# A change to a kernel

A Trainium2 kernel in raw Bass. Each change is traced through the code before it is run; then its result is given, and at the end why.

## The inputs

The reference program's inputs, by name, type and shape:

~~~text
x: float32 [16, 256, 128]
ctx_1024: float32 [16, 1601, 128]
mask_BxS2_if1: int32 [16, 1601]
g_xattn: float32 [1]
g_ffn: float32 [1]
L0_xattn_Wq: float32 [128, 128]
L0_xattn_Wk: float32 [128, 128]
L0_xattn_Wv: float32 [128, 128]
L0_xattn_Wo: float32 [128, 128]
L0_ffn_Wr: float32 [128, 8]
L0_ffn_br: float32 [8]
L0_ffn_W1: float32 [8, 128, 128]
L0_ffn_b1: float32 [8, 128]
L0_ffn_W2: float32 [8, 128, 128]
L0_ffn_b2: float32 [8, 128]
~~~

## The kernel

This version passes the check below. Parts that the changes do not touch are left out, as marked.

~~~python
from contextlib import ExitStack
import concourse.bass as bass
from concourse import mybir
ALU = mybir.AluOpType
ACT = mybir.ActivationFunctionType
AX_X = mybir.AxisListType.X
F32 = mybir.dt.float32
BF16 = mybir.dt.bfloat16
I32 = mybir.dt.int32
P = 128
NEG = -1e30
MAX_FLOOR = -1e29
# ... lines 13 to 19 left out
        self.par = k % 2
# ... lines 21 to 24 left out
    def count(self, per, done):
        return self.i * (2 * per) + (self.k * per + done)
    def landed(self, dmas):
        return self.i * (16 * dmas) + (self.k // 2 + 1) * 16 * dmas
def wait(eng, sem, value):
    if not (isinstance(value, int) and value <= 0):
        eng.wait_ge(sem, value)
# ... lines 32 to 37 left out
    def __init__(self, eng, sem, batch, per, start=0):
        self.eng, self.sem, self.batch, self.per, self.n = eng, sem, batch, per, start
# ... lines 40 to 45 left out
def build(nc, x, ctx, ctx_t, mask, g_xattn, g_ffn, wq_t, wk_t, wv_t, wo_t, wr, br, w1, b1, w2, b2, out):
    B, L, D = x.shape
# ... lines 48 to 53 left out
    NQ = L // P
# ... lines 55 to 60 left out
    TROWS = SROWS + 3
    VW = 32
    HW = 16
    RW = 2 * D + 2
# ... lines 65 to 76 left out
    with ExitStack() as stack:
# ... lines 78 to 85 left out
        ident = sb("ident", [P, P])
# ... lines 87 to 91 left out
        wq_s, wk_s, wv_s, wo_s = (sb(n, [P, D]) for n in ("wq_s", "wk_s", "wv_s", "wo_s"))
# ... lines 93 to 98 left out
        mean_w = sb("mean_w", [P, 1])
        zero = sb("zero", [P, 1])
        filler = sb("filler", [P, RW])
        mask_s = sb("mask_s", [B, L], I32)
        kb_s = sb("kb_s", [B, L], BF16)
        mask0 = sb("mask0", [1, B], I32)
        no_key = sb("no_key", [1, B])
        any_dead = sb("any_dead", [1, 1], I32)
        ctx_sum = sb("ctx_sum", [P, B, D])
        ctx_all = sb("ctx_all", [P, FULL + 1, D])
        csum_t = sb("csum_t", [P, B])
        vmean = sb("vmean", [B, D])
# ... lines 111 to 121 left out
        xn = sb("xn", [P, NQ, D])
        xn_t = sb("xn_t", [P, L])
# ... lines 124 to 140 left out
        cx_t = sb("cx_t", [P, L])
        rows = sb("rows", [P, 2, NQ, RW])
        lnb_st = sb("lnb_st", [P, NQ, 6])
        lnb_mv = sb("lnb_mv", [P, NQ, 2])
        lnb_ve = sb("lnb_ve", [P, NQ])
        lnb_rs = sb("lnb_rs", [P, NQ])
        lnb_nb = sb("lnb_nb", [P, NQ])
        x2n = sb("x2n", [P, NQ, D])
        x2n_t = sb("x2n_t", [P, L])
# ... lines 150 to 180 left out
        ma = ps("ma", [P, 512])
        mb = ps("mb", [P, 512])
        mc = ps("mc", [P, 512])
        mc_b = mc[:, :].bitcast(BF16)
        ei_bank, eh_bank, eo_bank = s_ps, t_ps, [ma, mb]
# ... lines 186 to 193 left out
        const_ready = sem("const_ready")
# ... lines 195 to 205 left out
        csum_sb = sem("ctx_sum_copied")
        vmean_ps = sem("value_mean_made")
        vmean_sb = sem("value_mean_copied")
# ... lines 209 to 217 left out
        xn_ready = sem("xn_ready")
        xt_ps = sem("xt_turned")
        xt_sb = sem("xt_copied")
        qk_ps = sem("qk_made")
        qk_sb = sem("qk_parts_made")
# ... lines 223 to 225 left out
        v_sb = sem("v_copied")
# ... lines 227 to 230 left out
        m_sb = sem("m_copied")
# ... lines 232 to 236 left out
        o_copied = sem("o_copied")
# ... lines 238 to 240 left out
        cx_ps = sem("cx_turned")
        cx_sb = sem("cx_copied")
        at_ps = sem("attn_made")
        x2_ready = sem("x2_ready")
        x2_out = sems("x2_out")
        lnb = sem("lnb_steps")
        lnb_pow = sem("lnb_pow")
        x2n_ready = sem("x2n_ready")
        x2t_ps = sem("x2t_turned")
        x2t_sb = sem("x2t_copied")
        lg_ps = sem("logits_made")
        rt = sem("route_steps")
        e_ready = sem("exp_ready")
        cum_ps = sem("counts_made")
        gs = sem("gate_steps")
        gated = sem("gated_rows")
        rs = sem("row_steps")
# ... lines 258 to 274 left out
        def ticks(eng, tick, between=None, after_first=None):
            def run(i, k):
                t = Batch(i, k)
                known = isinstance(i, int)
                on = [not known or 0 <= k - n < B for n in (-2, -1, 0, 1, 2, 3, 4)]
# ... lines 280 to 289 left out
            for k in range(LAST, B + 4):
# ... lines 291 to 305 left out
        def _(sp):
# ... lines 307 to 311 left out
            def weights():
                for w_s, w in ((wq_s, wq_t), (wk_s, wk_t), (wv_s, wv_t), (wo_s, wo_t), (wr_s, wr)):
# ... lines 314 to 318 left out
            def tick(batches, on):
                p, a, b, c, d, e, f = batches
                in_p, in_a, in_b, in_c, in_d, in_e, in_f = on
                def stack_half(hf):
                    wait_apart(sp, t_made, a.minus(2).count(LOADS, (hf + 1) * LOADS // 2), sp_passed)
                    if isinstance(a.i, int) and a.k < 2:
# ... lines 325 to 331 left out
                if in_p:
                    wait_apart(sp, xn_ready, p.minus(2).count(2, 2), sp_passed)
# ... lines 334 to 338 left out
                if in_c:
                    wait_apart(sp, x2_ready, c.minus(2).count(1, 1), sp_passed)
# ... lines 341 to 343 left out
                    if isinstance(c.i, int) and c.k == 0:
                        sp.wait_ge(vmean_sb, 1)
                        sp.dma_start(vm_dram, vmean[:, :]).then_inc(vmean_out, 16)
# ... lines 347 to 349 left out
                    wait_apart(sp, m_sb, c.count(2, 2), sp_passed)
                    sp.dma_start(qk[c.par][SROWS:TROWS, 8:16, 0:L], m3_t[:, 1, :]).then_inc(m_in[1][c.par], 16)
                if in_a:
                    wait_apart(sp, qk_sb, a.count(3, 3), sp_passed)
# ... lines 354 to 365 left out
                if in_b:
                    wait_apart(sp, m_sb, b.count(2, 1), sp_passed)
                    sp.dma_start(qk[b.par][SROWS:TROWS, 0:8, 0:L], m3_t[:, 0, :]).then_inc(m_in[0][b.par], 16)
                if in_d:
                    wait_apart(sp, x2_ready, d.count(1, 1), sp_passed)
                    sp.dma_start(out_t[bass.ds(d.num(), 1)].rearrange("o p j d -> p (o j) d"),
                                 rows[:, d.par, :, D:2 * D]).then_inc(x2_out[d.par], 16)
                if in_a:
                    stack_half(1)
                if isinstance(b.i, int) and -1 <= b.k < FILLS - 1:
# ... lines 376 to 400 left out
            for par in range(2):
                wait_apart(sp, sent[par], Batch(0, B - 2 + par).landed(NQ), sp_passed)
            def expert(e):
                first = isinstance(e.i, int) and e.k < 2
# ... lines 405 to 415 left out
        def _(pool):
            pool.memset(ident[:, :], 0.0).then_inc(const_base, 1)
# ... lines 418 to 422 left out
            for m, one in ((ident, 1.0), (ident_b, 1.0), (minus_b, -1.0)):
                pool.affine_select(out=m[:, :], in_=m[:, :], compare_op=ALU.not_equal, fill=one, base=0,
                                   pattern=[[-1, P]], channel_multiplier=1).then_inc(const_ready, 1)
            pool.affine_select(out=causal[:, :], in_=causal[:, :], compare_op=ALU.is_ge, fill=NEG, base=0,
                               pattern=[[-1, P]], channel_multiplier=1).then_inc(const_ready, 1)
            pool.affine_select(out=tri[:, :], in_=tri[:, :], compare_op=ALU.is_ge, fill=0.0, base=0,
                               pattern=[[1, P]], channel_multiplier=-1).then_inc(const_ready, 1)
# ... lines 430 to 432 left out
            pool.iota(token[:, :], [[P, NQ]], base=0, channel_multiplier=1,
                      allow_small_or_imprecise_dtypes=True).then_inc(const_ready, 1)
            def set_up():
# ... lines 436 to 443 left out
                pool.memset(ctx_sum[:, :, :], 0.0).then_inc(const_base, 1)
# ... lines 445 to 448 left out
                with pool.If(found):
                    with pool.Fori(0, B) as i:
# ... lines 451 to 455 left out
                        for n in range(FULL + 1):
                            one = ctx_sum[:, bass.ds(i, 1), :]
# ... lines 458 to 460 left out
            def tick(batches, on):
                p, a, b, c, d, e, f = batches
                in_p, in_a, in_b, in_c, in_d, in_e, in_f = on
                def mask_far(quad):
                    if in_c:
# ... lines 466 to 469 left out
                def mask_near(quad):
                    if in_c:
# ... lines 472 to 475 left out
                def dispatch(j):
                    if in_f:
                        if j == 0:
                            wait_apart(pool, gated, f.count(2, 2), pool_passed)
                            wait_apart(pool, rs, f.count(8, 8), pool_passed)
                        pool.indirect_dma_start(
                            out=rows_dram, out_offset=bass.IndirectOffsetOnAxis(ap=slot_i[:, f.par, j:j + 1], axis=0),
                            in_=rows[:, f.par, j, :], in_offset=None, bounds_check=N - 1, oob_is_err=False,
                        ).then_inc(sent[f.par], 16)
                if in_e:
                    pool.wait_ge(lnb, e.count(6, 5))
                    pool.tensor_tensor(lnb_rs[:, :], lnb_ve[:, :], half[:, :], ALU.pow).then_inc(lnb_pow, 1)
# ... lines 488 to 492 left out
                if in_p:
# ... lines 494 to 500 left out
                if in_e and isinstance(e.i, int) and e.k == 0:
                    pool.wait_ge(fill_out, 16 * FILLS)
            ticks(pool, tick, after_first=set_up)
            for par in range(2):
                pool.wait_ge(x2_out[par], Batch(0, B - 2 + par).landed(1))
                pool.wait_ge(sent[par], Batch(0, B - 2 + par).landed(NQ))
# ... lines 507 to 515 left out
                pool.wait_ge(eo_out[par], Batch(0, E - 2 + par).landed(CC))
        @block.scalar
        def _(act):
            act.wait_ge(g_in, 32)
            act.activation(tg[:, :], gates[:, :], ACT.Tanh).then_inc(tg_ready, 1)
            def means():
                act.wait_ge(csum_ps, 1)
                act.activation(csum_t[:, :], mb[:, 0:B], ACT.Copy).then_inc(csum_sb, 1)
                act.wait_ge(vmean_ps, 1)
                act.activation(vmean[:, :], mb[0:B, 0:D], ACT.Copy).then_inc(vmean_sb, 1)
            def tick(batches, on):
                p, a, b, c, d, e, f = batches
                in_p, in_a, in_b, in_c, in_d, in_e, in_f = on
                def exp(i):
                    if in_c:
                        quad = i // 3
                        if i % 3 == 0:
                            wait(act, pv, c.count(QUADS, quad - 1))
                        act.wait_ge(t_made, c.count(LOADS, i + 1))
                        act.activation(pt[:, quad % 2, 512 * (i % 3):512 * (i % 3) + 512], t_ps[i % 2][:, :], ACT.Exp,
                                       scale=SCALE).then_inc(t_exp, 1)
                def qk_part(n):
                    if in_a:
                        act.wait_ge(qk_ps, a.count(3, n + 1))
                        if n == 0:
                            wait(act, parts_out[a.par], a.minus(2).landed(5))
                        act.activation(parts[:, a.par, n, :], mb[:, :], ACT.Copy).then_inc(qk_sb, 1)
                def max_rows(bt, hf):
                    act.wait_ge(m_ps, bt.count(2, hf + 1))
                    wait(act, m_in[hf][1 - bt.par], bt.minus(1).landed(1))
                    act.activation(m3_t[:, hf, :], mc_b[0:24, 0:L], ACT.Copy).then_inc(m_sb, 1)
# ... lines 547 to 562 stand in the diff
                    if isinstance(b.i, int) and b.k == 0:
                        act.wait_ge(v_ones, 4)
                    for j in range(NQ):
                        for sub in range(2):
                            dst = v_aug[:, b.par, j, :, :].rearrange("p (n s) w -> p n s w", s=2)[:, :, sub,
# ... lines 568 to 573 stand in the diff
                if in_e:
                    act.wait_ge(lnb, e.count(6, 6))
                    wait(act, x2t_ps, e.count(1, 0))
                    wait(act, gated, e.count(2, 0))
                    for j in range(NQ):
                        act.activation(x2n[:, j, :], rows[:, e.par, j, D:2 * D], ACT.Identity, bias=lnb_nb[:, j:j + 1],
# ... lines 580 to 602 stand in the diff
                    wait(act, xt_ps, p.count(1, 0))
                    for j in range(NQ):
# ... lines 605 to 610 stand in the diff
                    for j in range(NQ):
                        act.activation(rows[:, e.par, j, 0:D], x2n[:, j, :], ACT.Identity, bias=zero[:, :],
                                       scale=gate[:, j:j + 1]).then_inc(gated, 1)
                exp(11)
# ... lines 615 to 621 left out
            def expert(e):
                if not (isinstance(e.i, int) and e.k == 0):
# ... lines 624 to 626 left out
                act.activation(e_in_t[:, e.par, :], ei_bank[e.par][:, :], ACT.Copy).then_inc(ei_sb, 1)
# ... lines 628 to 630 left out
        def _(dve):
# ... lines 632 to 634 left out
            dve.memset(mean_w[:, :], 1.0 / LK).then_inc(vconst, 1)
# ... lines 636 to 643 left out
            def tick(batches, on):
                p, a, b, c, d, e, f = batches
                in_p, in_a, in_b, in_c, in_d, in_e, in_f = on
                def reduce_max(i):
                    if in_b:
                        dve.wait_ge(s_made, b.count(LOADS, i + 1))
                        hs = heads(i // 3)
                        v = s_ps[i % 2][:, :]
                        if i % 3 < 2:
                            lo = hs[2 * (i % 3)]
                            o, v = max_far[:, lo:lo + 3:2, :], v.rearrange("p (h s k) -> p h s k", s=2, k=P)
                        else:
                            o, v = max_near[:, hs[0]:hs[0] + 7:2], v.rearrange("p (h k) -> p h k", k=P)
                        dve.tensor_reduce(o, v, AX_X, ALU.max).then_inc(s_max, 1)
                class SplitMax:
                    def __init__(self, bt, hf):
                        self.ch, self.bt, self.hf = Steps(dve, mch, bt, 15, 8 * hf), bt, hf
                        self.h8 = slice(8 * hf, 8 * hf + 8)
                        self.m = m3[:, hf, :, :, :]
                    def largest(self):
                        dve.wait_ge(s_max, self.bt.count(LOADS, (self.hf + 1) * LOADS // 2))
                        wait(dve, mch, self.bt.count(15, 8 * self.hf))
                        self.ch.did(dve.tensor_tensor(max_tmp[:, :], max_far[:, self.h8, 0], max_far[:, self.h8, 1],
                                                      ALU.max))
                    def negate(self):
                        self.ch.settle()
                        self.ch.did(dve.tensor_scalar(neg_max[:, 1, :], max_tmp[:, :], MAX_FLOOR, -1.0,
                                                      ALU.max, ALU.mult))
                        self.ch.did(dve.tensor_scalar(neg_max[:, 0, :], max_near[:, self.h8], MAX_FLOOR, -1.0,
                                                      ALU.max, ALU.mult))
                    def hi(self):
                        self.ch.settle()
                        wait(dve, m_ps, self.bt.minus(1).count(2, self.hf + 1))
                        self.ch.did(dve.tensor_copy(self.m[:, :, 0, :], neg_max[:, :, :]))
                    def rest(self):
                        self.ch.settle()
                        self.ch.did(dve.tensor_tensor(neg_res[:, :, :], neg_max[:, :, :], self.m[:, :, 0, :],
                                                      ALU.subtract))
                    def mid(self):
                        self.ch.settle()
                        self.ch.did(dve.tensor_copy(self.m[:, :, 1, :], neg_res[:, :, :]))
                    def lo(self):
                        self.ch.settle()
                        self.ch.did(dve.tensor_tensor(self.m[:, :, 2, :], neg_res[:, :, :], self.m[:, :, 1, :],
                                                      ALU.subtract))
                    def find_dead(self):
                        wait(dve, cxf, self.bt.minus(2).count(2, 2))
                        self.ch.did(dve.tensor_scalar(dead[:, self.bt.par, :, :], neg_max[:, :, 0:1], DEAD_AT, None,
                                                      ALU.is_ge))
                class Norm:
                    def __init__(self, sem, bt, mv, ve, rstd, nb, powd):
                        self.ch, self.bt, self.powd = Steps(dve, sem, bt, 6), bt, powd
# ... lines 696 to 701 stand in the diff
                        self.ch.n = NQ
                        wait_apart(dve, self.ch.sem, self.bt.count(6, NQ), dve_passed)
                        for j in range(NQ):
                            self.ch.did(dve.bn_aggr(self.mv[:, j, :], stats[:, j, :]))
                    def variance(self, readers):
                        wait(dve, readers, self.bt.count(2, 0))
                        self.ch.settle()
                        self.ch.did(dve.tensor_scalar(self.ve[:, :], self.mv[:, :, 1], EPS, None, ALU.add))
                    def offset(self):
                        dve.wait_ge(self.powd, self.bt.count(1, 1))
                        self.ch.did(dve.scalar_tensor_tensor(out=self.nb[:, :], in0=self.mv[:, :, 0], scalar=-1.0,
                                                             in1=self.rstd[:, :], op0=ALU.mult, op1=ALU.mult))
                if in_b:
                    max_0 = SplitMax(b, 0)
# ... lines 716 to 722 stand in the diff
                gate_steps = Steps(dve, gs, e, 5)
                place = Steps(dve, rs, f, 8, 2)
                o_view = ma[:, :].rearrange("p (j h w) -> p j h w", j=NQ, w=HW)
                def o_sums():
# ... lines 727 to 737 left out
                def o_fixed():
                    cx.settle()
                    dve.wait_ge(res_got[d.par], d.landed(2))
                    wait(dve, cx_ps, d.count(1, 0))
# ... lines 742 to 746 left out
                def residual():
                    dve.wait_ge(at_ps, d.count(1, 1))
                    dve.wait_ge(res_got[d.par], d.landed(2))
                    if isinstance(d.i, int) and d.k == 0:
# ... lines 751 to 753 left out
                    dve.scalar_tensor_tensor(out=rows[:, d.par, :, D:2 * D],
                                             in0=ma[:, 0:L].rearrange("p (j d) -> p j d", d=D),
                                             scalar=tg[:, 0:1], in1=x_res[:, d.par, :, :], op0=ALU.mult,
                                             op1=ALU.add).then_inc(x2_ready, 1)
                def logits():
                    dve.wait_ge(lg_ps, e.count(1, 1))
                    if isinstance(e.i, int) and e.k == 0:
                        dve.wait_ge(w_in, 96)
                        dve.wait_ge(const_base, 5 + 2 * E)
                    wait(dve, rt, e.count(6, 0))
                    lg_steps.did(dve.tensor_tensor(lg[:, :, :], mb[:, 0:NQ * E].rearrange("p (j e) -> p j e", e=E),
# ... lines 765 to 773 left out
                def ranks():
                    lg_steps.settle()
                    lg_steps.did(dve.scalar_tensor_tensor(out=w_rank[:, :, :], in0=lg_d[:, :, :], scalar=0.0,
                                                          in1=rank[:, :, :].to_broadcast([P, NQ, E]),
                                                          op0=ALU.is_ge, op1=ALU.mult))
                def best_rank():
                    lg_steps.settle()
                    lg_steps.did(dve.tensor_reduce(w_best[:, :], w_rank[:, :, :], AX_X, ALU.max))
                def chosen():
                    lg_steps.settle()
                    wait(dve, cum_ps, e.count(1, 0))
                    wait(dve, rs, e.count(8, 0))
# ... lines 786 to 795 left out
                def row_ends():
                    gate_steps.settle()
                    wait(dve, sent[e.par], e.minus(2).landed(NQ))
                    ro = rows[:, e.par, :, :]
                    gate_steps.did(dve.tensor_scalar(ro[:, :, 2 * D], gate[:, :], tg[:, 1:2], None, ALU.mult))
                    if isinstance(e.i, int) and e.k == 0:
                        dve.wait_ge(const_ready, 6)
                    gate_steps.did(dve.tensor_copy(ro[:, :, 2 * D + 1], token[:, :]))
                def next_tokens():
# ... lines 805 to 817 stand in the diff
                    place.settle()
                    place.did(dve.tensor_tensor(picked[:, 0:NQ, :], pos[:, :, :], onehot[:, :, :], ALU.mult))
                    place.did(dve.tensor_tensor(picked[:, NQ:2 * NQ, :], onehot[:, :, :],
                                                slot0[:, :, :].to_broadcast([P, NQ, E]), ALU.mult))
                def pick_sums():
                    place.settle()
                    place.did(dve.tensor_reduce(pick_sum[:, :], picked[:, :, :], AX_X, ALU.add))
# ... lines 825 to 827 left out
                    place.did(dve.tensor_scalar(over[:, :], pick_sum[:, 0:NQ], float(C), FAR, ALU.is_ge, ALU.mult))
                def slots_whole():
                    place.settle()
                    place.did(dve.tensor_tensor(slot_i[:, f.par, :], slot[:, :], over[:, :], ALU.add))
# ... lines 832 to 864 stand in the diff
                reduce_max(4)
# ... lines 866 to 931 stand in the diff
                wait(dve, eo, e.count(2 + CC, 0))
                dve.wait_ge(eo_ps, e.count(1, 1))
                dve.wait_ge(e2_in[e.par], e.landed(2))
                dve.wait_ge(er_in[e.par], e.landed(1))
                if not (isinstance(e.i, int) and e.k < 2):
                    dve.wait_ge(eo_out[e.par], e.minus(2).landed(CC))
                ch.did(dve.tensor_tensor(e_tmp[:, :, :], eo_bank[e.par][:, :].rearrange("p (c d) -> p c d", d=D),
                                         b2_s[:, e.par, :].unsqueeze(1).to_broadcast([P, CC, D]), ALU.add))
                ch.did(dve.tensor_copy(e_tok[:, e.par, :], e_rest[:, e.par, :, D + 1]))
                ch.settle()
                for j in range(CC):
                    ch.did(dve.scalar_tensor_tensor(out=e_out[:, e.par, j, :], in0=e_tmp[:, j, :],
                                                    scalar=e_rest[:, e.par, j, D:D + 1],
                                                    in1=e_rest[:, e.par, j, 0:D], op0=ALU.mult, op1=ALU.add))
            experts(dve, expert)
        @block.tensor
        def _(pe):
            def means():
                pe.wait_ge(qk_sb, 3)
                pe.wait_ge(csum_ready, 1)
                pe.wait_ge(vconst, 5)
                for n in range(B):
                    last = pe.matmul(mb[:, n:n + 1], ctx_sum[:, n, :], mean_w[:, :], start=True, stop=True)
                last.then_inc(csum_ps, 1)
                pe.wait_ge(csum_sb, 1)
                pe.matmul(mb[0:B, 0:D], csum_t[:, :], wv_s[:, :], start=True, stop=True).then_inc(vmean_ps, 1)
            def tick(batches, on):
                p, a, b, c, d, e, f = batches
                in_p, in_a, in_b, in_c, in_d, in_e, in_f = on
                def s_load(i):
                    if not in_b:
                        return
                    q = qk[b.par]
# ... lines 965 to 982 left out
                def t_load(i):
                    if not in_c:
                        return
                    q = qk[c.par]
                    if i % (LOADS // 2) == 0:
                        pe.wait_ge(m_in[i // (LOADS // 2)][c.par], c.landed(1))
                    wait(pe, t_exp, c.count(LOADS, i - 1))
                    hs, bank = heads(i // 3), t_ps[i % 2]
                    if i % 3 < 2:
                        for n, h in enumerate(hs[2 * (i % 3):2 * (i % 3) + 2]):
                            last = pe.matmul(bank[:, L * n:L * n + L], q[0:TROWS, h, L:L + P], q[0:TROWS, h, 0:L],
                                             start=True, stop=True)
                    else:
                        for n, h in enumerate(hs):
                            last = pe.matmul(bank[:, P * n:P * n + P], q[0:TROWS, h, L + P:2 * L],
                                             q[0:TROWS, h, P:L], start=True, stop=True)
                    last.then_inc(t_made, 1)
                def values(bt, quad):
                    pe.wait_ge(t_exp, bt.count(LOADS, 3 * quad + 3))
                    pe.wait_ge(t_masked, bt.count(2 * QUADS, 2 * quad + 2))
                    if quad == 0:
                        pe.wait_ge(v_sb, bt.count(4, 4))
                        wait(pe, o_copied, bt.count(1, 0))
                    hf = quad // 2
                    for g, h in enumerate(heads(quad)):
                        pe.matmul(o_ps[32 * g:32 * g + 32, hf * L:hf * L + L], v_aug[:, bt.par, 0, h, :],
                                  pt[:, quad % 2, L * g:L * g + L], start=quad == 0, stop=False,
                                  skip_group_check=True)
                    for g, h in enumerate(heads(quad)):
                        last = pe.matmul(o_ps[32 * g:32 * g + 32, hf * L + P:hf * L + L], v_aug[:, bt.par, 1, h, :],
                                         pt[:, quad % 2, 4 * L + P * g:4 * L + P * g + P], start=False,
                                         stop=quad == QUADS - 1, skip_group_check=True)
                    last.then_inc(pv, 1)
                def turn_max(bt, hf):
                    pe.wait_ge(mch, bt.count(15, 7 + 8 * hf))
                    wait(pe, m_sb, bt.count(2, hf))
                    for j in range(NQ):
                        last = pe.transpose(mc_b[0:24, j * P:j * P + P],
                                            m3[:, hf, j, :, :].rearrange("p a h -> p (a h)"), ident_b[:, :])
                    last.then_inc(m_ps, 1)
                def less_part(n):
                    if in_a:
                        pe.wait_ge(qk_sb, a.count(3, n + 1))
                        pe.matmul(mb[:, :], minus_b[:, :], parts[:, a.par, n, :], start=False, stop=n == 1,
                                  skip_group_check=True).then_inc(qk_ps, 1)
                s_load(0)
                t_load(0)
                if in_a:
                    wait(pe, rt, e.count(6, 0))
                    wait(pe, qk_sb, a.count(3, 0))
                    if isinstance(a.i, int) and a.k == 0:
                        pe.wait_ge(w_in, 96)
# ... lines 1035 to 1059 stand in the diff
                    turn_max(c, 1)
                s_load(3)
                t_load(3)
                s_load(4)
                less_part(1)
# ... lines 1065 to 1084 stand in the diff
                    for j in range(NQ):
                        for hf in range(2):
                            n = j * 2 + hf
                            last = pe.transpose(ma[:, n * P:n * P + P], o_sb[:, hf * L + j * P:hf * L + j * P + P],
# ... lines 1089 to 1094 stand in the diff
                    wait(pe, rt, e.count(6, 0))
                    for j in range(NQ):
# ... lines 1097 to 1104 stand in the diff
                    values(c, 1)
                s_load(8)
                t_load(8)
# ... lines 1108 to 1131 stand in the diff
                        pe.wait_ge(m_sb, b.count(2, 1))
                    elif in_c:
                        pe.wait_ge(m_sb, c.count(2, 2))
                    wait(pe, rs, f.count(8, 2))
                    n = NQ * E
                    for j in range(NQ + 1):
                        o = mc[:, E * j:E * j + E]
                        for jj in range(min(j + 1, NQ)):
# ... lines 1140 to 1157 stand in the diff
            pe.wait_ge(x2_ready, B)
            pe.wait_ge(x2t_sb, B)
            pe.wait_ge(rt, 6 * B)
            def second(e):
                pe.wait_ge(e2_in[e.par], e.landed(2))
                pe.wait_ge(eh_sb, e.count(1, 1))
                wait(pe, eo, e.minus(1).count(2 + CC, 1))
                for j in range(CC):
                    last = pe.matmul(eo_bank[e.par][:, j * D:(j + 1) * D], e_h[:, e.par, j * P:(j + 1) * P],
                                     w2_s[:, e.par, :], start=True, stop=True)
                last.then_inc(eo_ps, 1)
            def expert(e):
                pe.wait_ge(ex_in[e.par], e.landed(1))
                wait(pe, ei_sb, e.minus(1).count(1, 0))
                for j in range(CC):
                    last = pe.transpose(ei_bank[e.par][:, j * P:j * P + P], e_in[:, e.par, j, :], ident[:, :])
                last.then_inc(ei_ps, 1)
                if not (isinstance(e.i, int) and e.k == 0):
# ... lines 1176 to 1208 left out
~~~

## The check

Each version is built for the chip and then run in the instruction-level simulator with its race detector on. The run must end, and the outputs must be finite and agree with the reference within bounds. A version can fail by a data race, a semaphore race, a deadlock, NaN or inf, wrong values, a read of memory that it has not written, or a refusal by the build. The simulator fills memory that was never written with NaN and refuses most reads of bytes that still belong to an earlier tile.

## Change 1, to the kernel above

~~~diff
--- before.py
+++ after.py
@@ -547,16 +547,14 @@
                 if in_a:
                     act.wait_ge(xt_ps, a.count(1, 1))
                     wait(act, qk_ps, a.count(3, 0))
-                    act.activation(xn_t[:, :], ma[:, 0:L], ACT.Copy).then_inc(xt_sb, 1)
+                    act.activation(xn_t[:, :], mb[:, 0:L], ACT.Copy).then_inc(xt_sb, 1)
                 exp(0)
                 qk_part(0)
                 exp(1)
-                qk_part(1)
                 if in_d:
                     act.wait_ge(pv, d.count(QUADS, QUADS))
                     wait(act, o_turned, d.count(1, 0))
                     act.activation(o_sb[:, :], o_ps[:, :], ACT.Copy).then_inc(o_copied, 1)
-                exp(2)
                 if in_b:
                     act.wait_ge(v_ps, b.count(1, 1))
                     wait(act, pv, b.minus(2).count(QUADS, QUADS))
@@ -568,6 +566,8 @@
                                                                                                 HW * sub:HW * sub + DH]
                             src = ma[:, j * D:(j + 1) * D].rearrange("p (n s d) -> p n s d", s=2, d=DH)[:, :, sub, :]
                             act.activation(dst, src, ACT.Copy).then_inc(v_sb, 1)
+                exp(2)
+                qk_part(1)
                 if in_c:
                     max_rows(c, 1)
                 exp(3)
@@ -580,23 +580,19 @@
                                        scale=lnb_rs[:, j:j + 1]).then_inc(x2n_ready, 1)
                 exp(4)
                 qk_part(2)
+                exp(5)
                 if in_e:
                     act.wait_ge(x2t_ps, e.count(1, 1))
                     wait(act, lg_ps, e.count(1, 0))
-                    act.activation(x2n_t[:, :], ma[:, 0:L], ACT.Copy).then_inc(x2t_sb, 1)
-                exp(5)
+                    act.activation(x2n_t[:, :], mc[:, 0:L], ACT.Copy).then_inc(x2t_sb, 1)
                 exp(6)
                 exp(7)
                 exp(8)
-                if in_d:
-                    act.wait_ge(cx_ps, d.count(1, 1))
-                    wait(act, at_ps, d.count(1, 0))
-                    act.activation(cx_t[:, :], ma[:, 0:L], ACT.Copy).then_inc(cx_sb, 1)
+                if in_b:
+                    max_rows(b, 0)
                 if in_e:
                     act.wait_ge(rt, e.count(6, 3))
                     act.activation(lg_e[:, :, :], lg_d[:, :, :], ACT.Exp).then_inc(e_ready, 1)
-                if in_b:
-                    max_rows(b, 0)
                 exp(9)
                 if in_p:
                     act.wait_ge(lna, p.count(6, 6))
@@ -605,6 +601,10 @@
                         act.activation(xn[:, j, :], x_in[:, p.par, j, :], ACT.Identity, bias=lna_nb[:, j:j + 1],
                                        scale=lna_rs[:, j:j + 1]).then_inc(xn_ready, 1)
                 exp(10)
+                if in_d:
+                    act.wait_ge(cx_ps, d.count(1, 1))
+                    wait(act, at_ps, d.count(1, 0))
+                    act.activation(cx_t[:, :], ma[:, 0:L], ACT.Copy).then_inc(cx_sb, 1)
                 if in_e:
                     act.wait_ge(gs, e.count(5, 2))
                     wait(act, sent[e.par], e.minus(2).landed(NQ))
@@ -696,6 +696,8 @@
                         self.mv, self.ve, self.rstd, self.nb = mv, ve, rstd, nb
                     def stats(self, src, stats):
                         wait(dve, self.ch.sem, self.bt.count(6, 0))
+                        if self.ch.sem is lnb:
+                            dve.wait_ge(x2_ready, self.bt.count(1, 1))
                         for j in range(NQ):
                             self.ch.did(dve.bn_stats(stats[:, j, :], src[:, j, :]))
                     def mean(self, stats):
@@ -716,7 +718,6 @@
                 if in_c:
                     max_1 = SplitMax(c, 1)
                 norm_p = Norm(lna, p, lna_mv, lna_ve, lna_rs, lna_nb, lna_pow)
-                norm_d = Norm(lnb, d, lnb_mv, lnb_ve, lnb_rs, lnb_nb, lnb_pow)
                 norm_e = Norm(lnb, e, lnb_mv, lnb_ve, lnb_rs, lnb_nb, lnb_pow)
                 cx = Steps(dve, cxn, d, 3)
                 lg_steps = Steps(dve, rt, e, 6)
@@ -805,13 +806,13 @@
                     gate_steps.settle()
                     gate_steps.did(dve.tensor_scalar(token[:, :], token[:, :], float(L), None, ALU.add))
                 def queue_places():
-                    dve.wait_ge(cum_ps, e.count(1, 1))
-                    wait(dve, rs, e.count(8, 0))
+                    dve.wait_ge(cum_ps, f.count(1, 1))
+                    wait(dve, rs, f.count(8, 0))
                     n = NQ * E
                     dve.tensor_tensor(pos[:, :, :], mc[:, 0:n].rearrange("p (j e) -> p j e", e=E),
                                       carry[:, :, :].to_broadcast([P, NQ, E]), ALU.add).then_inc(rs, 1)
                 def queue_lengths():
-                    dve.wait_ge(rs, e.count(8, 1))
+                    dve.wait_ge(rs, f.count(8, 1))
                     n = NQ * E
                     dve.tensor_tensor(carry[:, 0, :], carry[:, 0, :], mc[:, n:n + E], ALU.add).then_inc(rs, 1)
                 def pick():
@@ -832,33 +833,39 @@
                 if in_c:
                     max_1.largest()
                 if in_e:
-                    norm_e.mean(lnb_st)
+                    norm_e.stats(rows[:, e.par, :, D:2 * D], lnb_st)
                 if in_c:
                     max_1.negate()
                 reduce_max(0)
                 if in_c:
                     max_1.hi()
                 if in_e:
-                    norm_e.variance(x2n_ready)
+                    norm_e.mean(lnb_st)
+                if in_f:
+                    queue_places()
                 if in_c:
                     max_1.rest()
                 if in_f:
-                    pick()
+                    queue_lengths()
                 reduce_max(1)
                 if in_c:
                     max_1.mid()
+                if in_e:
+                    norm_e.variance(x2n_ready)
                 if in_f:
-                    pick_sums()
+                    pick()
                 if in_c:
                     max_1.lo()
                 reduce_max(2)
                 if in_f:
+                    pick_sums()
+                reduce_max(3)
+                if in_f:
                     slots()
                 if in_e:
                     norm_e.offset()
                 if in_f:
                     slots_whole()
-                reduce_max(3)
                 if in_p:
                     dve.wait_ge(x_got[p.par], p.landed(1))
                     norm_p.stats(x_in[:, p.par, :, :], lna_st)
@@ -866,66 +873,57 @@
                 if in_p:
                     norm_p.mean(lna_st)
                 reduce_max(5)
+                if in_b:
+                    max_0.largest()
                 if in_p:
                     norm_p.variance(xn_ready)
                 if in_b:
-                    max_0.largest()
+                    max_0.negate()
                 if in_d:
                     o_sums()
                 if in_b:
-                    max_0.negate()
+                    max_0.hi()
+                reduce_max(6)
+                if in_b:
+                    max_0.rest()
                 if in_d:
                     o_inverse()
-                reduce_max(6)
                 if in_b:
-                    max_0.hi()
+                    max_0.mid()
+                reduce_max(7)
+                if in_b:
+                    max_0.lo()
                 if in_d:
                     o_scaled()
-                if in_b:
-                    max_0.rest()
                 if in_e:
                     logits()
+                reduce_max(8)
                 if in_d:
                     o_fixed()
-                reduce_max(7)
-                if in_b:
-                    max_0.mid()
                 if in_e:
                     logits_max()
                 if in_b:
-                    max_0.lo()
+                    max_0.find_dead()
+                reduce_max(9)
                 if in_e:
                     logits_less()
-                reduce_max(8)
-                if in_e:
-                    ranks()
-                if in_b:
-                    max_0.find_dead()
-                if in_e:
-                    best_rank()
                 if in_p:
                     norm_p.offset()
                 if in_e:
+                    ranks()
+                reduce_max(10)
+                if in_e:
+                    best_rank()
                     chosen()
-                reduce_max(9)
-                if in_e:
                     gates_sum()
-                reduce_max(10)
+                reduce_max(11)
                 if in_e:
                     gates_made()
                 if in_d:
                     residual()
                 if in_e:
                     row_ends()
-                reduce_max(11)
-                if in_e:
-                    queue_places()
-                if in_d:
-                    dve.wait_ge(x2_ready, d.count(1, 1))
-                    norm_d.stats(rows[:, d.par, :, D:2 * D], lnb_st)
-                if in_e:
                     next_tokens()
-                    queue_lengths()
             ticks(dve, tick, after_first=lambda: frame(dve, qk[0], qk_ones[0]))
             def expert(e):
                 ch = Steps(dve, eo, e, 2 + CC)
@@ -1035,25 +1033,25 @@
                     if isinstance(a.i, int) and a.k == 1:
                         pe.wait_ge(vmean_sb, 1)
                     pe.wait_ge(ctx_got[a.par], a.landed(1))
+                    pe.wait_ge(xt_sb, a.count(1, 1))
                     pe.matmul(mb[:, L:2 * L], wk_s[:, :], ctx_in[:, a.par, :], start=True, stop=False,
                               skip_group_check=True)
-                    pe.wait_ge(xt_sb, a.count(1, 1))
+                s_load(1)
+                if in_a:
                     pe.matmul(mb[:, 0:L], wq_s[:, :], xn_t[:, :], start=False, stop=False,
                               skip_group_check=True).then_inc(qk_ps, 1)
-                s_load(1)
                 t_load(1)
-                less_part(0)
                 if in_d:
                     values(d, QUADS - 1)
                 if in_b:
-                    if in_a:
-                        pe.wait_ge(xt_sb, a.count(1, 1))
                     wait(pe, x2_ready, e.count(1, 1))
+                    wait(pe, v_sb, b.count(4, 0))
                     for j in range(NQ):
                         last = pe.matmul(ma[:, j * D:(j + 1) * D], ctx_in[:, b.par, j * P:(j + 1) * P], wv_s[:, :],
                                          start=True, stop=True)
                     last.then_inc(v_ps, 1)
                 s_load(2)
+                less_part(0)
                 t_load(2)
                 if in_c:
                     wait(pe, rs, f.count(8, 2))
@@ -1065,20 +1063,9 @@
                 t_load(4)
                 if in_c:
                     values(c, 0)
-                if in_e:
-                    pe.wait_ge(x2n_ready, e.count(2, 2))
-                    if in_b:
-                        pe.wait_ge(v_sb, b.count(4, 4))
-                    if in_a:
-                        pe.wait_ge(xt_sb, a.count(1, 1))
-                    for j in range(NQ):
-                        last = pe.transpose(ma[:, j * P:j * P + P], x2n[:, j, :], ident[:, :])
-                    last.then_inc(x2t_ps, 1)
                 s_load(5)
                 t_load(5)
                 if in_d:
-                    if in_e:
-                        pe.wait_ge(x2t_sb, e.count(1, 1))
                     if in_b:
                         pe.wait_ge(v_sb, b.count(4, 4))
                     pe.wait_ge(o_copied, d.count(1, 1))
@@ -1089,6 +1076,16 @@
                                                 ident[:, :])
                     last.then_inc(o_turned, 1)
                 if in_e:
+                    pe.wait_ge(x2n_ready, e.count(2, 2))
+                    if in_c:
+                        pe.wait_ge(m_sb, c.count(2, 2))
+                    wait(pe, rs, f.count(8, 2))
+                    for j in range(NQ):
+                        last = pe.transpose(mc[:, j * P:j * P + P], x2n[:, j, :], ident[:, :])
+                    last.then_inc(x2t_ps, 1)
+                s_load(6)
+                t_load(6)
+                if in_e:
                     pe.wait_ge(x2t_sb, e.count(1, 1))
                     if in_a:
                         pe.wait_ge(qk_sb, a.count(3, 3))
@@ -1097,8 +1094,6 @@
                         last = pe.matmul(mb[:, E * j:E * j + E], x2n_t[:, j * P:(j + 1) * P], wr_s[:, :],
                                          start=True, stop=True)
                     last.then_inc(lg_ps, 1)
-                s_load(6)
-                t_load(6)
                 s_load(7)
                 t_load(7)
                 if in_c:
@@ -1108,24 +1103,36 @@
                 if in_b:
                     if in_c:
                         pe.wait_ge(m_sb, c.count(2, 2))
+                    wait(pe, x2t_sb, e.count(1, 1))
                     turn_max(b, 0)
                 s_load(9)
+                t_load(9)
+                s_load(10)
                 if in_d:
                     pe.wait_ge(cxf, d.count(2, 2))
                     for j in range(NQ):
                         last = pe.transpose(ma[:, j * P:j * P + P], cx_f[:, j, :], ident[:, :])
                     last.then_inc(cx_ps, 1)
-                t_load(9)
-                s_load(10)
                 t_load(10)
+                if in_c:
+                    values(c, 2)
+                s_load(11)
+                t_load(11)
+                if in_p:
+                    if isinstance(p.i, int) and p.k == 0:
+                        pe.wait_ge(const_ready, 5)
+                    pe.wait_ge(xn_ready, p.count(2, 2))
+                    wait(pe, rt, e.count(6, 1))
+                    wait(pe, qk_sb, a.count(3, 3))
+                    for j in range(NQ):
+                        last = pe.transpose(mb[:, j * P:j * P + P], xn[:, j, :], ident[:, :])
+                    last.then_inc(xt_ps, 1)
                 if in_d:
                     pe.wait_ge(cx_sb, d.count(1, 1))
                     for j in range(NQ):
                         last = pe.matmul(ma[:, j * D:(j + 1) * D], cx_t[:, j * P:(j + 1) * P], wo_s[:, :],
                                          start=True, stop=True)
                     last.then_inc(at_ps, 1)
-                if in_c:
-                    values(c, 2)
                 if in_e:
                     pe.wait_ge(rt, e.count(6, 6))
                     if in_b:
@@ -1140,18 +1147,6 @@
                             last = pe.matmul(o, (tri if jj == j else ones_b)[:, :], onehot[:, jj, :],
                                              start=jj == 0, stop=jj == min(j, NQ - 1))
                     last.then_inc(cum_ps, 1)
-                s_load(11)
-                t_load(11)
-                if in_p:
-                    if isinstance(p.i, int) and p.k == 0:
-                        pe.wait_ge(const_ready, 5)
-                    pe.wait_ge(xn_ready, p.count(2, 2))
-                    wait(pe, x2_ready, d.count(1, 1))
-                    wait(pe, v_sb, b.count(4, 4))
-                    wait(pe, xt_sb, p.count(1, 0))
-                    for j in range(NQ):
-                        last = pe.transpose(ma[:, j * P:j * P + P], xn[:, j, :], ident[:, :])
-                    last.then_inc(xt_ps, 1)
             ticks(pe, tick, means)
             pe.wait_ge(s_max, LOADS * B)
             pe.wait_ge(t_exp, LOADS * B)
~~~

### Trace

1. The diff in order.
 - ACT: `xn_t` is copied from `mb[:, 0:L]` instead of `ma`. `qk_part(1)` and `exp(2)` move after the value copies.
 - ACT: `x2n_t` is copied from `mc` instead of `ma`, after `exp(5)`. `max_rows(b, 0)` moves up, and the `cx_t` copy moves after `exp(10)`.
 - DVE: `stats` gains an `x2_ready` wait for `lnb`; `norm_d` is dropped and `norm_e.stats` starts the next tick.
 - DVE: `queue_places` and `queue_lengths` use `f`; max, norm, output and route steps are reordered.
 - PE: the `xt_sb` wait moves before the `wk_s` matmul. `wq_s` moves after `s_load(1)`, and `less_part(0)` after `s_load(2)`.
 - PE: the value matmul loses its `xt_sb` wait and gains `v_sb`.
 - PE: the `x2n` transposes leave `ma` for `mc` and come after the `o_sb` transposes, which lose `x2t_sb`. Logits come after load 6, and `turn_max(b, 0)` gains `x2t_sb`.
 - PE: `cx_f`, `values(c, 2)`, the `xn` transposes (now `mb`), `at_ps` and counts are reordered.

2. Numbering: the offsets `(-2, -1, 0, 1, 2, 3, 4)` give p=k+2, a=k+1, b=k, c=k-1, d=k-2, e=k-3, f=k-4. Ticks run from -2 to B+3.

3. Does the ACT order block PE? PE issues the value matmul before `t_load(2)`, and ACT copies values before `exp(2)`. `less_part(0)` needs `qk_sb` at 1, made before `exp(1)`, and precedes `t_load(2)`. ACT then runs `exp(2)` and `qk_part(1)`, which needs `qk_ps` at 2, already issued. `less_part(1)` needs `qk_sb` at 2, and `t_load(4)` needs `t_exp` at 3. No cycle here.

4. Does the new `x2n` place block? ACT makes `x2n` after `exp(3)`. PE transposes after load 5, which needs `exp(3)`, and ACT copies after `exp(5)`. `t_load(6)` needs five exps, through `exp(4)`, and logits follow. `exp(5)` needs only `t_load(5)`, already issued. The order closes.

5. `mc` has three users. `turn_max(c, 1)` is read by `max_rows(c, 1)`, closed by `m_sb` `c.count(2, 2)`. Counts of f are read by `queue_places` and `queue_lengths`, closed by `rs` `f.count(8, 2)`. The `x2n` result is copied before `turn_max(b, 0)` by `x2t_sb`. Counts of e come after `rt` 6, reached only through logits, which PE issued after `x2t_sb`. The bank is fp32 [P, 512] and L=NQ*P fits as it did in `ma`. Dtypes match, since `x2n`, `ident` and `mc` are fp32.

6. `stats` of e: `rows[:, e.par, :, D:2 * D]` was made by `residual` in the preceding tick. `x2_ready` `count(1, 1)` orders it on DVE. The Trainium skill says a same-engine read-after-write needs such a wait, and it is present. `wait(dve, lnb, count(6, 0))` covers prior norm steps. `queue_lengths` waits on `rs` at `f.count(8, 1)`, and `place` starts at 2 in f; these agree.

7. `mb` steady state: the `xn` transposes wait for `rt` 1 (logits read) and `qk_sb` 3 (parts read). The next tick waits `xt_sb` before `wk_s` with `start=True`, so bits are cleared only after the copy. Logits wait `qk_sb` 3. Those places close.

8. `mb` at start-up is different. Who uses it between the transposes of batch 1 and their copy? Tick -1 has a=0 and p=1. PE ends it with the batch 1 `xn` transposes into `mb[:, 0:L]`. PE `means` waits `qk_sb` 3, which batch 0 reaches in tick -1, and tick 0 (a.k=1) waits `vmean_sb`, so `means` must sit between them on PE. Its waits are `qk_sb`, `csum_ready`, `vconst` and `csum_sb`; none is `xt_sb`.

9. `means` writes `mb[:, n:n + 1]` for n in 0..B-1 over 128 partitions, then `mb[0:B, 0:D]`. Both lie inside `mb[:, 0:L]`. ACT copies batch 1 at the head of tick 0. If its `means` hook stands at the matching place (the call is left out), it reads overwritten columns after `vmean_ps`. The first B query columns and the first B feature rows of batch 1 are then wrong but finite. Before, `xn` stood in `ma`, out of reach. This is a wrong-value fault visible at the final comparison.

10. `ma` steady state: `at_ps` of the preceding tick is read by `residual`. The value matmul waits `x2_ready` `e.count(1, 1)`, then the `o_sb` transposes wait `v_sb` 4. This closes while `in_b` holds.

11. Does it close in the drain? The removed waits before the `o_sb` transposes are `x2n_ready` and `x2t_sb`. Take k=B: b is off, c=B-1 is on. `turn_max(c, 1)` waits `mch` 15, incremented by DVE after the previous tick's `residual`. DVE is strict FIFO by the Trainium skill's engine queue text, so this tick closes.

12. Take k=B+1: a, b and c are off; d=B-1, e=B-2. In tick B, PE issued `at_ps` for B-2 into `ma`, and DVE `residual` reads `ma[:, 0:L]` and increments `x2_ready`. In tick B+1 PE runs no loads and no `turn_max`. It runs `values(d, QUADS - 1)`, waiting `t_exp` and `t_masked`, then `if in_b` is false, then `o_copied`, then the transposes into `ma[:, n * P:n * P + P]`, n=0..3.

13. Could `o_copied` carry the order? ACT waits `pv` and the old `o_turned`. ACT's last DVE wait in tick B is `gs` 2 of e=B-3, from `gates_made`, which stands before `residual`. PE's count matmul waits `rt` 6 of B-3, also before `residual`. The maximum rows reaching the T loads come from early tick B. Pool's printed DVE waits in tick B are `lnb` 5 and `rs` 8 of older batches, both before `residual`. None covers `x2_ready` of B-2.

14. The order came before through `x2n_ready` of e: `lnb` 6 followed the `x2_ready` wait in the norm. Now `x2n_ready` is waited only after the `o_sb` transposes. So the PE write and DVE read of `ma` in one bank and the same quadrants are unordered. The Trainium skill's PSUM page calls a TensorE write beside a VectorE read in one bank and quadrant a collision. The lines of `ticks` that were left out could add order only by something not printed.

15. Weighing: step 12 is an unordered access that a race detector reports in the run, during the drain. Step 9 is wrong data seen only when outputs are compared. Deadlock found no support. The forecast is a data race on `ma`, with wrong values next.

Verdict before the run: it fails with a data race (chance of passing: 4 in 100).

### Result

The version failed with a data race.

~~~text
PsumBankConflict: PSUM bank conflict (core 0): PE WRITE(ma) and the earlier DVE READ(ma) both use PSUM bank 5, partitions 0-31, and nothing orders them: the earlier instruction is DVE instruction #969 and engine PE is only synchronized with DVE instructions through #968.
Prior Instruction I-2987 : DVE TensorScalarPtr wait:S[x2_out0]>=112 out=[dt.float32@rows_set+128:[[1032, 128], [258, 2], [1, 128]]] in=[dt.float32@ma_set:[[512, 128], [1, 256]], dt.float32@tg_set:[[2, 128], [1, 1]], dt.float32@x_res_set:[[512, 128], [1, 256]]] op0=AluOpType.mult reverse0=False op1=AluOpType.add reverse1=False apply_transpose=False is_tensor_scalar_addr=False is_scalar_tensor_tensor=True is_tensor_tensor_scan=False negate_second_output=False  update:S[x2_ready]++1
Current Instruction I-4997 :  PE Matmult wait:S[o_copied]>=16 out=[dt.float32@ma_set:[[512, 128], [1, 128]]] in=[dt.float32@ident_set:[[128, 128], [1, 128]], dt.float32@o_sb_set:[[512, 128], [1, 128]]] start_tensor_calc=True stop_tensor_calc=True is_transpose=True tile_size=(128, 128) tile_position=(0, 0) 
~~~

## Trying a fix

Steps 12 to 14 found this: the `o_sb` transpose, released by `o_copied` at 16, overwrites `ma` while `residual`, DVE instruction #969, reads it; PE knows only #968. It needs `x2_ready` for `e`. Step 9's startup overwrite in `mb` is mended too, by moving `means` to idle `ma`.

~~~diff
--- before.py
+++ after.py
@@ -521,7 +521,7 @@
             def means():
                 act.wait_ge(csum_ps, 1)
-                act.activation(csum_t[:, :], mb[:, 0:B], ACT.Copy).then_inc(csum_sb, 1)
+                act.activation(csum_t[:, :], ma[:, 0:B], ACT.Copy).then_inc(csum_sb, 1)
                 act.wait_ge(vmean_ps, 1)
-                act.activation(vmean[:, :], mb[0:B, 0:D], ACT.Copy).then_inc(vmean_sb, 1)
+                act.activation(vmean[:, :], ma[0:B, 0:D], ACT.Copy).then_inc(vmean_sb, 1)
             def tick(batches, on):
                 p, a, b, c, d, e, f = batches
@@ -950,8 +950,8 @@
                 pe.wait_ge(vconst, 5)
                 for n in range(B):
-                    last = pe.matmul(mb[:, n:n + 1], ctx_sum[:, n, :], mean_w[:, :], start=True, stop=True)
+                    last = pe.matmul(ma[:, n:n + 1], ctx_sum[:, n, :], mean_w[:, :], start=True, stop=True)
                 last.then_inc(csum_ps, 1)
                 pe.wait_ge(csum_sb, 1)
-                pe.matmul(mb[0:B, 0:D], csum_t[:, :], wv_s[:, :], start=True, stop=True).then_inc(vmean_ps, 1)
+                pe.matmul(ma[0:B, 0:D], csum_t[:, :], wv_s[:, :], start=True, stop=True).then_inc(vmean_ps, 1)
             def tick(batches, on):
                 p, a, b, c, d, e, f = batches
@@ -1070,4 +1070,5 @@
                         pe.wait_ge(v_sb, b.count(4, 4))
                     pe.wait_ge(o_copied, d.count(1, 1))
+                    wait(pe, x2_ready, e.count(1, 1))
                     for j in range(NQ):
                         for hf in range(2):
~~~

In tick B+1, `e` is B-2, so PE waits for the very `residual` the message names; that increment comes from the preceding tick, which adds no cycle. `means` now uses `ma`, unused until the value matmul of tick 0, and PE waits `vmean_sb` before that. Batch 1 then keeps its columns in `mb`. The remaining risk is the left-out hook placement or a fault that the early stop hid; both look small. Chance of passing: 87 in 100.

The patched version passed the check.

The run confirms that the added wait orders the two instructions of the message; the patched version was not run on a chip. It cures the fault. While `b` is on, the value matmul already waits for that count, so the wait adds an order only where `b` is off. The `means` hunk was not run alone, and the cause states the startup overwrite flatly although the hook's call on ACT is left out. `mc`, idle then too, would also serve.

## Why change 1 failed

The deciding rule is stated by the message and by the Trainium skill's PSUM page: a TensorE write and a VectorE read of one bank and quadrant need ordering. The page measures `PSUM_COLLISION` and wrong reads on overlap, and a late residual would read the transposed `o_sb`. A chip can be harmed.

Before the change the `x2n` transposes stood in `ma` ahead of these lines, and their `x2n_ready` wait carried the order.

The trace in hindsight. The forecast was right, by the real cause. Steps 12 to 14 decided it, and they hold.

Step 13 credits `gs` 2 to `gates_made`, whose body is left out. The printed lines still place that count before `residual`: `gs` has five steps a batch, `row_ends` and `next_tokens` make the last three, and both are called after `residual`, while `gates_sum` and `gates_made` are called before it. That fits how far the PE was synchronized. Steps 8 and 9 rest on the left-out placing of the hook in `ticks`. The wrong values they foresee were never shown by a run, since the first one stopped at the race. The patched version does not have that fault, since its `means` no longer use `mb`. The first result settles step 14's doubt: the left-out lines of `ticks` add no order for this pair.

To carry over. When a reordering moves one user of a PSUM bank elsewhere, list the waits that left with it, and check the remaining users in the drain ticks, where waits under other batches' conditions such as `if in_b` vanish.
